# A change to a kernel

A Trainium2 kernel in raw Bass. Each change is traced through the code before it is run; then its result is given, and at the end why.

## The inputs

The reference program's inputs, by name, type and shape:

~~~text
x: float32 [8, 128, 256]
ctx_2048: float32 [8, 128, 256]
L0_attn_w_qkv: float32 [256, 768]
L0_attn_w_o: float32 [256, 256]
L0_xattn_ssm_kernel: float32 [16, 256]
L0_xattn_D: float32 [16]
L0_ffn_w_gate: float32 [1024, 256]
L0_ffn_w_up: float32 [1024, 256]
L0_ffn_w_down: float32 [256, 1024]
L0_ffn_ln_weight: float32 [1024]
L1_attn_Wx: float32 [96, 256]
L1_attn_Wdt: float32 [256, 64]
L1_attn_bdt: float32 [256]
L1_attn_A_log: float32 [256, 16]
L1_attn_D: float32 [256]
L1_xattn_ln_w: float32 [256]
L1_xattn_ln_b: float32 [256]
L1_xattn_wq: float32 [2048, 256]
L1_xattn_wq_scale: float32 []
L1_xattn_q_in_scale: float32 [256]
L1_xattn_wqx: float32 [2048, 256]
L1_xattn_wqx_scale: float32 []
L1_xattn_qx_in_scale: float32 [256]
L1_xattn_wk: float32 [1024, 256]
L1_xattn_wk_scale: float32 []
L1_xattn_k_in_scale: float32 [256]
L1_xattn_wv: float32 [1024, 256]
L1_xattn_wv_scale: float32 []
L1_xattn_v_in_scale: float32 [256]
L1_xattn_w_kv_x: float32 [2048, 256]
L1_xattn_qln_w: float32 [128]
L1_xattn_qln_b: float32 [128]
L1_xattn_kln_w: float32 [128]
L1_xattn_kln_b: float32 [128]
L1_xattn_qxln_w: float32 [128]
L1_xattn_qxln_b: float32 [128]
L1_xattn_kxln_w: float32 [128]
L1_xattn_kxln_b: float32 [128]
L1_xattn_wproj: float32 [256, 4096]
L1_xattn_proj_w_scale: float32 []
L1_xattn_proj_in_scale: float32 []
L1_xattn_proj_smooth: float32 [4096]
L1_ffn_router_w: float32 [16, 256]
L1_ffn_w_gate: float32 [16, 256, 176]
L1_ffn_w_up: float32 [16, 256, 176]
L1_ffn_w_down: float32 [16, 176, 256]
L1_ffn_sh_gate: float32 [256, 704]
L1_ffn_sh_up: float32 [256, 704]
L1_ffn_sh_down: float32 [704, 256]
L1_ffn_sh_gate_w: float32 [256, 1]
~~~

## The kernel

This version passes the check below. Parts that the changes do not touch are left out, as marked.

~~~python
import math
from contextlib import ExitStack
import concourse.bass as bass
from concourse import mybir
ALU = mybir.AluOpType
ACT = mybir.ActivationFunctionType
AX = mybir.AxisListType
F32 = mybir.dt.float32
BF16 = mybir.dt.bfloat16
U16 = mybir.dt.uint16
B, S, D = 8, 128, 256
P = 128
# ... lines 13 to 18 left out
DTR, NST = 64, 16
# ... lines 20 to 23 left out
MC = -(-FM // P)
# ... lines 25 to 32 left out
def wait(eng, sem, n):
    if n > 0:
        eng.wait_ge(sem, n)
# ... lines 36 to 45 left out
    def take(self, shape, dt=F32):
        n = math.prod(shape)
        words = n if dt == F32 else (n + 1) // 2
        ap = self.t[:, self.at:self.at + words]
        self.at += words
        if dt != F32:
            ap = ap.bitcast(dt)
        if len(shape) == 2:
            ap = ap.rearrange("p (a b) -> p a b", b=shape[1])
        if len(shape) == 3:
            ap = ap.rearrange("p (a b c) -> p a b c", b=shape[1], c=shape[2])
        return ap
# ... lines 58 to 75 left out
        self.ps = ctx.enter_context(nc.psum_tensor("ps", [P, 8, 512], F32))
# ... lines 77 to 180 left out
def attention(k):
    a, ps = k.a, k.ps
    A = Arena(k.arena)
# ... lines 184 to 306 left out
    def scalar(act, link):
        def values(b):
            act.wait_ge(qkv_psum, b + 1)
            wait(act, mixed, 2 * (b - 1))
            act.copy(v1[:, b % 2 * NH0:(b % 2 + 1) * NH0, 0:HD0],
                     ps[:, 1, 0:D].rearrange("p (h d) -> p h d", d=HD0)).then_inc(v_ready, 1)
        def turned_qk(b):
            act.wait_ge(qkT_psum, b + 1)
            wait(act, scores, 2 * b)
            act.copy(qkT.rearrange("p (e c) t -> p e (c t)", e=2), ps[:, 2:4, :]).then_inc(qkT_ready, 1)
# ... lines 317 to 320 left out
        def turned_p(b, g):
            act.wait_ge(pT_psum, 2 * b + g + 1)
            wait(act, mixed, 2 * b + g - 1)
            act.copy(pT[:, g * HH:(g + 1) * HH, :].rearrange("p (a h) t -> p a (h t)", a=2),
                     ps[:, 4 + 2 * g:6 + 2 * g, :]).then_inc(pT_ready, 1)
        def turned_mix(b, g):
            act.wait_ge(mixed, 2 * b + g + 1)
            wait(act, backed, 2 * (b - 1) + g + 1)
            act.copy(oU[:, g, :], ps[:, 4 + 2 * g, 0:2 * P]).then_inc(oU_ready, 1)
        def turned_o(b):
            act.wait_ge(oT_psum, b + 1)
            wait(act, out_psum, b)
            act.copy(oT.rearrange("p c t -> p (c t)"), ps[:, 1, D:2 * D]).then_inc(oT_ready, 1)
# ... lines 334 to 486 left out
    a, ps = k.a, k.ps
# ... lines 488 to 491 left out
    A = Arena(k.arena)
# ... lines 493 to 630 left out
def ffn(k):
    a, ps = k.a, k.ps
    A = Arena(k.arena)
# ... lines 634 to 742 left out
    def scalar(act, link):
        def front(b):
            act.wait_ge(xqT_psum, b + 1)
            wait(act, up_psum, b - 1)
            act.copy(xqT[b % 2].rearrange("p c t -> p (c t)"),
# ... lines 748 to 763 left out
        def turned(b):
            act.wait_ge(hqT_psum, b + 1)
            wait(act, down_psum, b - 1)
            act.copy(hqT[b % 2].rearrange("p c t -> p (c t)"),
# ... lines 768 to 780 left out
            if b + 2 < B:
                quantise_x(b + 2)
            if b:
                square(b - 1)
            if b in (3, 5):
                act.wait_ge(sq_done, b)
                k.proj.square(act, 12 + b // 4, k.junk)
                act.wait_ge(k.proj.squared, 13 + b // 4)
        rounded(0)
        rounded(1)
        turned(0)
        square(B - 1)
        for b in range(B):
            if b:
                turned(b)
            if b + 2 < B:
                rounded(b + 2)
    def tensor(pe):
        pe.wait_ge(k.ternary_ready, 3)
        def front(b):
            pe.wait_ge(xq_ready, b + 1)
            wait(pe, silu_ready, b - 1)
            for c in range(KC):
                last = pe.transpose(ps[:, GATE[b % 2], 0:P].bitcast(BF16)[:, c * P:(c + 1) * P],
                                    xq[b % 2][:, c * P:(c + 1) * P], k.ident_bf[:, :])
            last.then_inc(xqT_psum, 1)
        def project(b, w, bank, done):
            for n in range(2):
                for c in range(KC):
                    last = pe.matmul(ps[:, bank + n, :], xqT[b % 2][:, c, :], w[:, c, n * 512:n * 512 + 512],
                                     start=(c == 0), stop=(c == KC - 1))
            last.then_inc(done, 1)
        front(0)
        for b in range(B):
            pe.wait_ge(xqT_ready, b + 1)
            project(b, gate, GATE[b % 2], gate_psum)
            if b == 0:
                pe.wait_ge(k.x_done, 2)
            if b + 1 < B:
                front(b + 1)
            wait(pe, h_raw, b - 1)
            project(b, up, UP[b % 2], up_psum)
        def turn(b):
            pe.wait_ge(hq_ready, b + 1)
            wait(pe, hqT_ready, b - 1)
            for c in range(FC):
                last = pe.transpose(ps[:, 4 + b % 2, :].bitcast(BF16)[:, c * P:(c + 1) * P],
                                    hq[b % 2][:, c * P:(c + 1) * P], k.ident_bf[:, :])
            last.then_inc(hqT_psum, 1)
        turn(0)
        for b in range(B):
            if b + 1 < B:
                turn(b + 1)
            pe.wait_ge(hqT_ready, b + 1)
            if b < 2:
                pe.wait_ge(h_raw, B - 1)
            wait(pe, added, b - 1)
            for c in range(FC):
                last = pe.matmul(ps[:, 6 + b % 2, 0:D], hqT[b % 2][:, c, :], down[:, c, :], start=(c == 0),
                                 stop=(c == FC - 1))
            last.then_inc(down_psum, 1)
    def gpsimd(pool, link):
        def root(n, first, last):
            some = slice(first, last)
            pool.wait_ge(sq_done, last)
            link(pool.tensor_scalar(hms[:, some], ss[:, some], 1.0 / FF, 1e-6, ALU.mult, ALU.add))
            pool.tensor_tensor(hr[:, some], hms[:, some], minus_half[:, some], ALU.pow).then_inc(rms_ready, 1)
        link(pool.memset(minus_half, -0.5))
        pool.wait_ge(lnw_loaded, 16)
        for b in range(B):
            pool.wait_ge(h_raw, b + 1)
            pool.tensor_tensor(h[b], raw[b % 2], lnw, ALU.mult).then_inc(h_ready, 1)
            if b == FIRST:
                root(0, 0, FIRST)
        root(1, FIRST, B)
    return {"sync": sync, "vector": vector, "scalar": scalar, "tensor": tensor, "gpsimd": gpsimd}
def scan(k):
    a, ps = k.a, k.ps
    N = B * S
    A = Arena(k.arena)
# ... lines 861 to 867 stand in the diff
    unsplit = [A.take([k.proj.SPLIT]), k.XN[:, 0:k.proj.SPLIT // D, :].rearrange("p b d -> p (b d)")]
    A = Arena(k.arena, 15080)
    wx = A.take([KC, DTR + 2 * NST])
    bdt, dskip = A.take([KC]), A.take([KC])
    decay = A.take([KC, NST])
    one = A.take([2 * NST])
    assert A.at <= 15360, A.at
    pick = k.skip_bf[:, :]
    wdt = Arena(k.arena, 18432).take([D])
    w = k.proj
    dt_rows = state[1]
    R0, R1 = DTR, DTR + 2 * NST
    K3 = 3 * 2 * NST
    rest = state[0][R0:R1, :]
    high = state[1][R0:R1, 0:N // 2].bitcast(BF16)
    middle = state[1][R0:R1, N // 2:].bitcast(BF16)
    tmp = [read[0], read[1]]
    acc = k.XN.rearrange("p b d -> p (b d)").rearrange("p (c n) -> p c n", c=KC)
    w_loaded = k.sem("sc_w_loaded")
    low_psum = k.sem("sc_low_psum")
    low_ready = k.sem("sc_low_ready")
    dt_psum = k.sem("sc_dt_psum")
    dt_abs = k.sem("sc_dt_abs")
    dt_relu = k.sem("sc_dt_relu")
    dt_log = k.sem("sc_dt_log")
    dt_ready = k.sem("sc_dt_ready")
    acc_ready = k.sem("sc_acc_ready")
    parts_ready = k.sem("sc_parts_ready")
    pick_ready = k.sem("sc_pick_ready")
    b_psum = k.sem("sc_b_psum")
    c_psum = k.sem("sc_c_psum")
    dA_ready = k.sem("sc_dA_ready")
    dBx_ready = k.sem("sc_dBx_ready")
    state_ready = k.sem("sc_state_ready")
    c_taken = k.sem("sc_c_taken")
    read0_ready = k.sem("sc_read0_ready")
    read1_ready = k.sem("sc_read1_ready")
    summed = k.sem("sc_summed")
    out_psum = k.sem("sc_out_psum")
# ... lines 907 to 912 stand in the diff
                         (bdt, a["bdt"].rearrange("p c o -> p (c o)")),
                         (dskip, a["D1"].rearrange("p c o -> p (c o)")),
                         (decay, a["A_log"])):
            sp.dma_start(dst, src).then_inc(w_loaded, 16)
    def vector(dve, link):
        k.norm_vector(dve, link, 6, early=B - 1)
        for t in dA:
            last = dve.memset(t.rearrange("p (b s) -> p b s", s=S)[:, :, 0:1], 0.0)
        link(last)
        k.cross_constants(dve, link)
        def softplus(c):
            dve.wait_ge(dt_log, c + 1)
            dve.wait_ge(dt_relu, c + 1)
            dve.tensor_tensor(dt[:, c, :], dt[:, c, :], tmp[c], ALU.add).then_inc(dt_ready, 1)
        def scaled(c):
            dve.wait_ge(dt_ready, c + 1)
            link(dve.tensor_tensor(dtx[:, c, :], dt[:, c, :], k.XT[:, c, :], ALU.mult))
        dve.wait_ge(low_psum, 2)
        rows = banks(6)[R0:R1, :]
        link(dve.tensor_copy(high, rows))
        link(dve.tensor_tensor(rest, rows, high, ALU.subtract))
        link(dve.tensor_copy(middle, rest))
        dve.tensor_copy(parts[0:2 * NST, :], high)
        dve.tensor_copy(parts[2 * NST:4 * NST, :], middle)
        dve.tensor_tensor(parts[4 * NST:6 * NST, :], rest, middle, ALU.subtract).then_inc(parts_ready, 1)
        for c in range(KC):
            dve.wait_ge(dt_abs, c + 1)
# ... lines 940 to 963 stand in the diff
        dve.scalar_tensor_tensor(acc[:, 0, :], k.XT[:, 0, :], dskip[:, 0:1], banks(4), ALU.mult,
                                 ALU.add).then_inc(acc_ready, 1)
        for j in range(2):
            half = slice(512 * j, 512 * j + 512)
            dve.wait_ge(summed, len(STEPS) + j)
            dve.scalar_tensor_tensor(acc[:, 1, half], k.XT[:, 1, half], dskip[:, 1:2], ps[:, 6 + j, :], ALU.mult,
                                     ALU.add).then_inc(acc_ready, 1)
        for j in range(4):
            if j == 2:
                k.norm_apply(dve, link, 7, k.X, [0])
            dve.wait_ge(out_psum, j + 1)
            last = dve.tensor_tensor(k.X[:, 2 * j:2 * j + 2, :].rearrange("p b d -> p (b d)"),
                                     k.X[:, 2 * j:2 * j + 2, :].rearrange("p b d -> p (b d)"),
                                     ps[:, j, :], ALU.add)
            if j == 0:
                link(last)
                k.norm_stats(dve, link, k.X, [0])
        link(last)
        dve.sem_inc(k.x_done, 1)
    def scalar(act, link):
        k.norm_scalar(act, 6)
        act.wait_ge(w_loaded, 80)
        link(act.activation(decay, decay, ACT.Exp))
        link(act.activation(decay, decay, ACT.Copy, scale=-1.0))
        k.turn_scalar(act, 2)
        for i in range(14, 16):
            w.square(act, i, k.junk)
        for j in range(2):
            act.wait_ge(low_psum, j + 1)
            act.copy(dt_rows[0:DTR, 512 * j:512 * j + 512], ps[0:DTR, 6 + j, :]).then_inc(low_ready, 1)
        for c in range(KC):
            act.wait_ge(dt_psum, c + 1)
            act.activation(tmp[c], banks(2 + 2 * c), ACT.Abs, bias=bdt[:, c:c + 1]).then_inc(dt_abs, 1)
            act.wait_ge(dt_abs, c + 1)
            link(act.activation(tmp[c], tmp[c], ACT.Exp, scale=-1.0))
        for c in range(KC):
            act.activation(tmp[c], tmp[c], ACT.Ln, bias=1.0).then_inc(dt_log, 1)
        for i, (n, c) in enumerate(STEPS):
            if i < 2:
                act.wait_ge(dt_ready, i + 1)
            wait(act, state_ready, i - 1)
            act.activation(dA[i % 2].rearrange("p (b s) -> p b s", s=S)[:, :, 1:],
                           dt[:, c, :].rearrange("p (b s) -> p b s", s=S)[:, :, 1:], ACT.Exp,
                           scale=decay[:, c, n:n + 1]).then_inc(dA_ready, 1)
            if i < len(w.chunks):
                w.split_scalar(act, i, unsplit[i % 2])
# ... lines 1010 to 1016 stand in the diff
        for j in range(2):
            pe.wait_ge(k.xt_ready, 10 + 2 * j)
            for c in range(KC):
                last = pe.matmul(ps[0:R1, 6 + j, :], wx[:, c, :], k.XT[:, c, 512 * j:512 * j + 512], start=(c == 0),
                                 stop=(c == KC - 1))
            last.then_inc(low_psum, 1)
        for c in range(KC):
            for j in range(2):
                if c == 0:
                    pe.wait_ge(low_ready, j + 1)
                last = pe.matmul(ps[:, 2 + 2 * c + j, :], wdt[0:DTR, c * P:(c + 1) * P],
                                 dt_rows[0:DTR, 512 * j:512 * j + 512], start=True, stop=True)
            last.then_inc(dt_psum, 1)
        def spread(n, first, bank, done):
            for j in range(2):
                last = pe.matmul(ps[:, bank + j, :], pick[0:K3, first + n:first + n + 1].broadcast_to([K3, P]), parts[0:K3, 512 * j:512 * j + 512],
                                 start=True, stop=True)
            last.then_inc(done, 1)
        def accumulate(i):
            n, c = STEPS[i]
            pe.wait_ge(read1_ready if c else read0_ready, n + 1)
            for j in range(2):
                last = pe.matmul(ps[:, 4 + 2 * c + j, :], k.ident[:, :], read[i % 2][:, 512 * j:512 * j + 512],
                                 start=(n == 0), stop=(n == NST - 1), skip_group_check=True)
                if i == len(STEPS) - 1:
                    last.then_inc(summed, 1)
            if i < len(STEPS) - 1:
# ... lines 1044 to 1061 stand in the diff
            for c in range(KC):
                last = pe.transpose(ps[:, b // 2, (b % 2) * D + c * P:(b % 2) * D + (c + 1) * P],
                                    acc[:, c, b * S:(b + 1) * S], k.ident[:, :])
            if b % 2:
                last.then_inc(out_psum, 1)
    def gpsimd(pool, link):
        M = 2 * NST
        pool.tensor_tensor(one[0:K3, :], k.ident[0:K3, 0:M], k.ident[0:K3, M:2 * M], ALU.add).then_inc(pick_ready, 1)
        pool.wait_ge(pick_ready, 1)
        pool.tensor_tensor(one[0:K3, :], one[0:K3, :], k.ident[0:K3, 2 * M:3 * M], ALU.add).then_inc(pick_ready, 1)
        pool.wait_ge(pick_ready, 2)
        pool.tensor_copy(pick[0:K3, :], one[0:K3, :]).then_inc(pick_ready, 1)
        w.total_pool(pool, link)
        for i, (n, c) in enumerate(STEPS):
            if i < len(w.chunks):
                w.split_pool(pool, i, unsplit[i % 2])
# ... lines 1078 to 1084 stand in the diff
    ORDER = ("q", "qx", "k", "v")
    COLS = {"q": NQ * HD, "qx": NQ * HD, "k": G * HD, "v": G * HD}
    SPLIT = 1024
    RANGE = 60000.0
    def __init__(self, k):
        self.k = k
        self.base, at = {}, 0
        for m in ("q", "k", "v", "qx"):
            self.base[m] = at
            at += KC * self.COLS[m]
        self.kvx_at = at
        self.ct = k.CT[:, :, :].rearrange("p c n -> p (c n)")
        self.kvx = k.wide[:, at:at + KC * 2 * G * HD].rearrange("p (c n) -> p c n", c=KC)
        self.in_scale = k.sb("in_scale", [P, KC, 4])
        self.w_scale = k.sb("w_scale", [P, 4])
        self.proj_scale = k.sb("proj_scale", [P, 2])
        self.norm2 = k.sb("norm2", [P, 24])
        self.norm2_all = k.sb("norm2_all", [P, 24])
        self.total = k.sb("total", [P, 9])
        self.ranged = k.sb("ranged", [P, 9])
        self.factor = k.sb("factor", [P, KC, 4])
        self.head_mean = k.sb("head_mean", [P, 12, G])
        self.loaded = k.sem("pw_loaded")
        self.proj_loaded = k.sem("pw_proj_loaded")
        self.squared = k.sem("pw_squared")
        self.meaned = k.sem("pw_meaned")
        self.centred = k.sem("pw_centred")
        self.summed = k.sem("pw_summed")
        self.factors_ready = k.sem("pw_factors_ready")
        self.scaled = k.sem("pw_scaled")
        self.split = k.sem("pw_split")
        self.centring = [self.raw(m, c)[:, n:n + G * HD] for m in ("q", "qx", "k") for c in range(KC)
                         for n in range(0, self.COLS[m], G * HD)]
        self.centring += [self.kvx[:, c, 0:G * HD] for c in range(KC)]
        self.chunks = [(k.wide, self.base[m] + c * self.COLS[m] + n, self.factor[:, c, j:j + 1])
                       for j, m in enumerate(self.ORDER) for c in range(KC)
                       for n in range(0, self.COLS[m], self.SPLIT)]
        self.chunks += [(k.wide, n, self.ranged[:, 4:5])
                        for n in range(self.kvx_at, self.kvx_at + KC * 2 * G * HD, self.SPLIT)]
        self.chunks += [(self.ct, n, self.ranged[:, 5:6]) for n in range(0, KC * B * S, self.SPLIT)]
        self.chunks += [(k.side, n, self.ranged[:, 6:7]) for n in range(0, 2 * NQ * D, self.SPLIT)]
    def raw(self, m, c):
        at = self.base[m] + c * self.COLS[m]
        return self.k.wide[:, at:at + self.COLS[m]]
    def parts(self, tensor, at):
        lo = at // self.SPLIT * self.SPLIT
        both = tensor[:, lo:lo + self.SPLIT].bitcast(mybir.dt.float16)
        return both[:, at - lo:self.SPLIT], both[:, self.SPLIT + at - lo:]
    def load(self, sp):
        a = self.k.a
        sp.dma_start(self.in_scale[:, :, :], a["in_scales"]).then_inc(self.loaded, 16)
        sp.dma_start(self.w_scale[:, :], a["w_scales"].broadcast_to([P, 4])).then_inc(self.loaded, 16)
        sp.dma_start(self.proj_scale[:, :], a["proj_scales"].broadcast_to([P, 2])).then_inc(self.loaded, 16)
        for m in self.ORDER:
            w = self.k.wide[:, self.base[m]:self.base[m] + KC * self.COLS[m]].rearrange("p (c n) -> p c n", c=KC)
            sp.dma_start(w, a["w" + m].rearrange("(c p) n -> p c n", p=P)).then_inc(self.loaded, 16)
        sp.dma_start(self.kvx, a["w_kv_x"].rearrange("(c p) n -> p c n", p=P)).then_inc(self.loaded, 16)
    def load_proj(self, sp):
        sp.dma_start(self.k.side[:, :].rearrange("p (c n) -> p c n", n=D),
                     self.k.a["wproj"].rearrange("(c p) n -> p c n", p=P)).then_inc(self.proj_loaded, 16)
    def square(self, act, i, junk):
        if i == 0:
            act.wait_ge(self.centred, 10)
        if i == 8:
            act.wait_ge(self.centred, len(self.centring))
            act.wait_ge(self.k.ctx_loaded, 32)
        if i == 12:
            act.wait_ge(self.proj_loaded, 16)
        wait(act, self.squared, i)
        if i < 8:
            m, c = self.ORDER[i // 2], i % 2
            n = self.COLS[m]
            act.activation(junk[:, 0:n], self.raw(m, c), ACT.Square, scale=self.in_scale[:, c, i // 2:i // 2 + 1],
                           accum_out=self.norm2[:, i:i + 1]).then_inc(self.squared, 1)
        elif i < 12:
            src = self.kvx[:, i % 2, :] if i < 10 else self.k.CT[:, i % 2, :]
            act.activation(junk[:, 0:src.shape[1]], src, ACT.Square,
                           accum_out=self.norm2[:, i:i + 1]).then_inc(self.squared, 1)
        else:
            act.activation(junk, self.k.side[:, 2048 * (i - 12):2048 * (i - 11)], ACT.Square,
# ... lines 1165 to 1176 left out
    def total_pool(self, pool, link):
# ... lines 1178 to 1180 left out
        pool.partition_all_reduce(n2[:, :], self.norm2[:, :], P,
                                  bass.bass_isa.ReduceOp.add).then_inc(self.summed, 1)
        pool.wait_ge(self.summed, 1)
# ... lines 1184 to 1199 left out
    def split_scalar(self, act, i, tmp):
# ... lines 1201 to 1205 left out
        act.mul(tmp, tensor[:, at:at + self.SPLIT], scale).then_inc(self.scaled, 1)
        act.wait_ge(self.scaled, 2 * i + 1)
        act.copy(self.parts(tensor, at)[0], tmp).then_inc(self.scaled, 1)
    def split_pool(self, pool, i, tmp):
        tensor, at, _ = self.chunks[i]
        hi, lo = self.parts(tensor, at)
        pool.wait_ge(self.scaled, 2 * i + 2)
        pool.tensor_tensor(lo, tmp, hi, ALU.subtract).then_inc(self.split, 1)
class Moe:
# ... lines 1215 to 1217 left out
    def __init__(self, k, at):
# ... lines 1219 to 1254 left out
        self.scaled = k.sem("mo_scaled")
# ... lines 1256 to 1270 left out
    def home(self, up, u):
        if not up:
            return self.k.wide, KC * P * u
        for tensor, at, u0, n in self.homes[1:]:
            if u0 <= u < u0 + n:
                return tensor, at + KC * P * (u - u0)
    def chunk(self, v):
        u = self.PAIR * (v // 2)
        tensor, at = self.home(v % 2, u)
        return tensor[:, at:at + self.words(u, self.PAIR)]
    def parts(self, up, u):
        u0 = u // self.PAIR * self.PAIR
        tensor, at = self.home(up, u0)
        n = self.words(u0, self.PAIR)
        both = tensor[:, at:at + n].bitcast(mybir.dt.float16)
# ... lines 1286 to 1339 left out
    def scale(self, dve, v):
# ... lines 1341 to 1346 left out
        dve.tensor_scalar(self.unsplit(v)[:, 0:c.shape[1]], c, self.ranged[:, v % 2:v % 2 + 1], None,
                          ALU.mult).then_inc(self.scaled, 1)
    def high_part(self, act, v):
        c = self.chunk(v)
        n = c.shape[1]
        act.wait_ge(self.scaled, v + 1)
        act.copy(c.bitcast(mybir.dt.float16)[:, 0:n], self.unsplit(v)[:, 0:n]).then_inc(self.high, 1)
# ... lines 1354 to 1356 left out
        both = c.bitcast(mybir.dt.float16)
# ... lines 1358 to 1385 left out
    def take_turned(self, act, h, r, out):
# ... lines 1387 to 1390 left out
        act.copy(self.xT, out).then_inc(self.xt_copied, 1)
        act.copy(self.xhi[h][:, :, 2 * r * S:(2 * r + 2) * S].rearrange("p c (b s) -> p c b s", b=2),
# ... lines 1393 to 1457 left out
def cross(k):
    a, ps, w, moe = k.a, k.ps, k.proj, k.moe
    NG, QH, KH = 4 * B, 8, 4
    BLK = MAXB * HD
    A = Arena(k.arena)
# ... lines 1463 to 1582 left out
    def tensor(pe):
# ... lines 1584 to 1706 left out
        blocks.spread(pe, 0)
# ... lines 1708 to 1710 left out
        blocks.spread(pe, 1)
# ... lines 1712 to 1852 left out
    def scalar(act, link):
# ... lines 1854 to 1896 left out
        def take_pT(g, t):
# ... lines 1898 to 1900 left out
            act.copy(flat(pT[t]), ps[:, 4 + t, :]).then_inc(pT_ready, 1)
# ... lines 1902 to 2001 left out
class Blocks:
    COMB_BANK, OUT_BANK = 6, 4
    def __init__(self, k):
        self.k, self.moe, self.ps = k, k.moe, k.ps
        A = Arena(k.arena, 1920)
# ... lines 2007 to 2034 left out
    def spread(self, pe, n):
        moe, (h, j), m = self.moe, self.order[n], self.rows(n)
        if j == 0:
            pe.wait_ge(moe.combT_ready, 2 * h + 2)
            pe.wait_ge(moe.pick_ready, 3)
        wait(pe, self.gated_ready, n)
        pe.matmul(self.ps[0:m, self.COMB_BANK, :], moe.pick[0:49, j * P:j * P + m], moe.combT[h][0:49], start=True,
                  stop=True).then_inc(self.comb_psum, 1)
# ... lines 2043 to 2079 left out
def experts(k):
    ps, moe, blocks = k.ps, k.moe, k.blocks
    SPARE = ps[:, 7, :]
    N = 2 * MC
    def tensor(pe):
        for n in range(N):
            if n > 2:
                blocks.project(pe, n, 0)
            if n > 1:
                blocks.spread(pe, n)
# ... lines 2090 to 2101 left out
        blocks.lower(pe, N - 1)
    def vector(dve, link):
        for n in range(N):
# ... lines 2105 to 2121 left out
    def scalar(act, link):
# ... lines 2123 to 2125 left out
        for n in range(N):
# ... lines 2127 to 2181 left out
def kernel(**inputs):
# ... lines 2183 to 2190 left out
    arrays = {
# ... lines 2192 to 2197 left out
        "pick": np.repeat(np.concatenate([np.eye(32, NST), np.eye(32, NST), np.eye(NST)]).astype(f32), P, axis=1),
# ... lines 2199 to 2240 left out
~~~

## The check

Each version is built for the chip and then run in the instruction-level simulator with its race detector on. The run must end, and the outputs must be finite and agree with the reference within bounds. A version can fail by a data race, a semaphore race, a deadlock, NaN or inf, wrong values, a read of memory that it has not written, or a refusal by the build. The simulator fills memory that was never written with NaN and refuses most reads of bytes that still belong to an earlier tile.

## Change 1, to the kernel above

~~~diff
--- before.py
+++ after.py
@@ -861,7 +861,7 @@
     dt = A.take([KC, N])
     dtx = A.take([KC, N])
     dA = [A.take([N]) for _ in range(2)]
-    dBx, c_copy = A.take([N]), A.take([N])
+    c_copy = A.take([N])
     state = [A.take([N]) for _ in range(2)]
     read = [A.take([N]) for _ in range(2)]
     parts = A.take([N], BF16)
@@ -907,6 +907,8 @@
     STEPS = [(n, c) for n in range(NST) for c in range(KC)]
     def banks(i):
         return ps[:, i:i + 2, :].rearrange("p a b -> p (a b)")
+    def home(n, c):
+        return 2 * ((n + c) % 2)
     def sync(sp):
         sp.wait_ge(k.x_done, 2)
         for dst, src in ((wx, a["Wx"].rearrange("(c p) n -> p c n", p=P)), (wdt[0:DTR], a["Wdt"]),
@@ -940,24 +942,22 @@
             dve.tensor_scalar(dt[:, c, :], banks(2 + 2 * c), bdt[:, c:c + 1], 0.0, ALU.add,
                               ALU.max).then_inc(dt_relu, 1)
         softplus(0)
+        softplus(1)
         scaled(0)
+        scaled(1)
         for i, (n, c) in enumerate(STEPS):
-            if i == 1:
-                softplus(1)
-                scaled(1)
-            dve.wait_ge(b_psum, n + 1)
-            wait(dve, state_ready, i - 1)
-            product = banks(0) if c else dBx
-            dve.tensor_tensor(product, dtx[:, c, :], banks(0), ALU.mult).then_inc(dBx_ready, 1)
+            product = banks(home(n, c))
+            dve.wait_ge(b_psum, i + 1)
+            dve.tensor_tensor(product, dtx[:, c, :], product, ALU.mult).then_inc(dBx_ready, 1)
             dve.wait_ge(dBx_ready, i + 1)
             dve.wait_ge(dA_ready, i + 1)
             wait(dve, read1_ready if c else read0_ready, n)
             dve.tensor_tensor_scan(state[c], dA[c], product, 0.0, ALU.mult, ALU.add).then_inc(state_ready, 1)
             if c:
                 dve.wait_ge(state_ready, i + 1)
-                dve.wait_ge(c_taken, n + 1)
-                wait(dve, summed, i - 1)
-                dve.tensor_tensor(read[1], state[1], banks(2), ALU.mult).then_inc(read1_ready, 1)
+                dve.wait_ge(c_psum, n + 1)
+                wait(dve, summed, 2 * n - 1)
+                dve.tensor_tensor(read[1], state[1], banks(home(n, 0)), ALU.mult).then_inc(read1_ready, 1)
         dve.wait_ge(k.xt_psum, 12)
         dve.wait_ge(w.split, len(w.chunks))
         dve.wait_ge(summed, len(STEPS) - 1)
@@ -1010,7 +1010,7 @@
             if c:
                 act.wait_ge(c_psum, n + 1)
                 wait(act, read0_ready, n)
-                act.copy(c_copy, banks(2)).then_inc(c_taken, 1)
+                act.copy(c_copy, banks(home(n, 0))).then_inc(c_taken, 1)
     def tensor(pe):
         k.turn_tensor(pe, 3, 2)
         pe.wait_ge(w_loaded, 80)
@@ -1044,18 +1044,24 @@
                 last.then_inc(summed, 1)
         pe.wait_ge(pick_ready, 3)
         pe.wait_ge(parts_ready, 1)
-        spread(0, 0, 0, b_psum)
+        spread(0, 0, home(0, 0), b_psum)
         pe.wait_ge(dt_relu, 2)
-        spread(0, NST, 2, c_psum)
+        spread(0, 0, home(0, 1), b_psum)
         for n in range(NST):
+            if n:
+                accumulate(2 * n - 1)
+            pe.wait_ge(state_ready, 2 * n + 1)
+            spread(n, NST, home(n, 0), c_psum)
+            if n:
+                accumulate(2 * n - 2)
             if n + 1 < NST:
                 pe.wait_ge(state_ready, 2 * n + 2)
-                spread(n + 1, 0, 0, b_psum)
+                spread(n + 1, 0, home(n + 1, 0), b_psum)
                 pe.wait_ge(read1_ready, n + 1)
                 pe.wait_ge(c_taken, n + 1)
-                spread(n + 1, NST, 2, c_psum)
-            accumulate(2 * n)
-            accumulate(2 * n + 1)
+                spread(n + 1, 0, home(n + 1, 1), b_psum)
+        accumulate(len(STEPS) - 2)
+        accumulate(len(STEPS) - 1)
         for b in range(B):
             if b in (0, 4):
                 pe.wait_ge(acc_ready, 2 + b // 4)
@@ -1078,7 +1084,7 @@
             if c == 0:
                 pool.wait_ge(c_taken, n + 1)
                 pool.wait_ge(state_ready, i + 1)
-                wait(pool, summed, i - 1)
+                wait(pool, summed, 2 * n)
                 pool.tensor_tensor(read[0], state[0], c_copy, ALU.mult).then_inc(read0_ready, 1)
     return {"sync": sync, "vector": vector, "scalar": scalar, "tensor": tensor, "gpsimd": gpsimd}
 class Projections:
~~~

### Trace

1. The hunks in order.
- Arena: `dBx` is dropped, so `c_copy`, `state`, `read`, `parts` and `unsplit[0]` move down 1024 words.
- `home(n, c)` is added and gives bank 0 or 2.
- Vector: `softplus(1)` and `scaled(1)` move before the loop. `product` is always `banks(home(n, c))`. `b_psum` is counted per step. The `read[1]` multiply waits on `c_psum` instead of `c_taken`, on `summed` 2n-1, and reads `banks(home(n, 0))`.
- Scalar: `c_copy` reads `banks(home(n, 0))`.
- Tensor: B is spread once per step, C goes to `home(n, 0)`, and the accumulates run in the order 1, 0, 3, 2, ..., 30, 31.
- Pool: the `read[0]` write waits on `summed` 2n.

2. Arena. The words are `dt` 0-2048, `dtx` to 4096, `dA` to 6144, `c_copy` to 7168, `state` to 9216, `read` to 11264, `parts` (bf16, 512 words) to 11776, `unsplit[0]` to 12800. The next arena starts at 15080, so nothing overlaps inside the phase. Could a moved buffer hit one of ffn's that is still read? The first writes to moved buffers (`dt_rows`, `high`) follow `low_psum`, which TensorE raises after all its ffn matmuls; the PSUM page of the Trainium skill says matmuls complete in program order. That covers ffn's matmul operands. Where cross first writes the arena is left out, so nothing is concluded there. No name `dBx` remains in the printed lines.

3. softplus moved. Could it deadlock? `softplus(1)` waits on `dt_log` 2 and `dt_relu` 2. ScalarE issues both Ln activations before its STEPS loop, and both relus are earlier on VectorE. `scaled(1)` waits on `dt_ready` 2. No cycle arises.

4. Banks. For even n: B(n,0) and C(n) use banks 0-1, B(n,1) uses 2-3. For odd n the pairs swap.
- Start: `spread(0, 0, home(0, 0), b_psum)` fills 0-1, giving `b_psum` 1. After `dt_relu` 2, banks 2-3 take B(0,1), giving `b_psum` 2. Banks 2-5 held dt sums; the relus read them after the Abs activations, so both readers are finished.
- n=0: `state_ready` 1 means scan 0 has read its product in 0-1, then C(0) goes there. `state_ready` 2 means scan 1 has left 2-3, then B(1,0) goes there. `read1_ready` 1 and `c_taken` 1 mean both readers of C(0) are done, then B(1,1) goes into 0-1.
- n=1: C(1) enters 2-3 after `state_ready` 3; B(2,0) enters 0-1 after `state_ready` 4; B(2,1) enters 2-3 after `read1_ready` 2 and `c_taken` 2.
- n=15: C(15) enters 2-3 after `state_ready` 31; no further spread follows.
TensorE's overwrites are all ordered after the readers.

5. Is the in-place product legal? `dve.tensor_tensor(product, dtx[:, c, :], product, ALU.mult)` has one PSUM input, one SBUF input and an fp32 PSUM output. The skill's PSUM page permits at most one PSUM tensor input and 4-byte writes, so it is legal. The scan starts after `dBx_ready` i+1, which this multiply raises.

6. `summed` counts. The increments are: acc(1) gives 1, acc(0) 2, acc(3) 3, acc(2) 4. Thus `summed` 2n-1 means acc(2n-1) is done, and 2n means acc(2n-2) is done.
- `read[1]` at n overwrites what acc(2n-1) reads; its wait 2n-1 fits.
- `read[0]` at n overwrites what acc(2n-2) reads; its wait 2n fits.
- The tail: acc(29) gives 29, acc(28) 30, acc(30) 31, acc(31) 32 and 33. VectorE waits on 31 for bank pair 4, then 32 and 33 for banks 6 and 7. All fit. Each accumulate pair still starts with n=0 first, since acc(0) and acc(1) precede acc(2) and acc(3).

7. Deadlock around a middle trip, n=7. TensorE: acc(13) needs `read1_ready` 7; then `state_ready` 15; C(7); acc(12) needs `read0_ready` 7. Pool's `read[0]` for n=6 needs `c_taken` 7, `state_ready` 13 and `summed` 12, all from earlier trips. ScalarE's copy for n=7 needs `c_psum` 8 and `read0_ready` 7. VectorE's step 15 needs `b_psum` 16, issued in TensorE's trip 6. Its multiply needs `c_psum` 8 and `summed` 13, both raised before TensorE waits on `state_ready` 16. Nothing waits on a later event; the counts advance.

8. The removed wait. Before, VectorE had `dve.wait_ge(c_taken, n + 1)` before reading the C banks. Now it has `dve.wait_ge(c_psum, n + 1)`. ScalarE reads the same banks with
`act.wait_ge(c_psum, n + 1)`, `wait(act, read0_ready, n)`, `act.copy(c_copy, banks(home(n, 0)))`.
Does anything else order these two reads? For n=0, VectorE needs `state_ready` 2, `c_psum` 1 and no `summed` wait. None of them follows `c_taken` 1. In the other direction, ScalarE's copy needs `c_psum` 1 and its own earlier work (dA for step 1, a split); none follows `read1_ready` 1. For n=7, VectorE's `summed` 13 follows acc(13), a matter of trip 6, so it says nothing about copy 7. The pair is unordered in every trip.

9. Does read against read matter? Both cover banks 0-1 (or 2-3) on all 128 partitions, so every quadrant coincides. The skill's PSUM page says that ScalarE-read with VectorE-read on one bank and quadrant raises `PSUM_COLLISION`, with wrong data for the readers, and that the guard must be a semaphore. The kernel's own code agrees: `dve.wait_ge(dt_abs, c + 1)` stands before the relu, although that relu writes `dt`, not `tmp`, and only reads the banks that Abs reads. Where two readers do share banks unordered, after `low_psum`, they take partitions 0-63 and 64-95, different quadrants. The removed `c_taken` wait served the same purpose.

10. Could timing keep them apart? C(n) can land while VectorE runs product and scan of step 2n+1, so the copy may often finish early. But ScalarE may be held behind the split of a chunk or `read0_ready` n, and no semaphore guarantees the gap.

11. Weighing. Bank reuse, accumulate order, `summed` counts and the arena hold. The one fault found is the unordered ScalarE and VectorE access to the C banks, first met at n=0. The forecast is a PSUM bank conflict reported by the race detector. The remaining doubt is whether the detector reports two reads that merely may overlap.

Verdict before the run: it fails with a data race (chance of passing: 14 in 100).

### Result

The version failed with a data race.

~~~text
PsumBankConflict: PSUM bank conflict (core 0): DVE READ(ps) and the earlier Activation READ(ps) both use PSUM bank 0, partitions 0-31, and nothing orders them: the earlier instruction is Activation instruction #195 and engine DVE is only synchronized with Activation instructions through #192.
Prior Instruction I-3806 : ACT TensorCopy wait:S[sc_c_psum]>=1 out=[dt.float32@arena_set+6144:[[18688, 128], [1, 1024]]] in=[dt.float32@ps_set:[[4096, 128], [1, 1024]]]  update:S[sc_c_taken]++1
Current Instruction I-851 : DVE TensorTensor wait:S[sc_c_psum]>=1 out=[dt.float32@arena_set+10240:[[18688, 128], [1, 1024]]] in=[dt.float32@arena_set+8192:[[18688, 128], [1, 1024]], dt.float32@ps_set:[[4096, 128], [1, 1024]]] op=AluOpType.mult  update:S[sc_read1_ready]++1
~~~

## Trying a fix

Steps 8 and 9 found it: I-3806 is ScalarE's `c_copy` read and I-851 VectorE's `read[1]` multiply, both waiting only on `sc_c_psum` 1; synchronization stops at #192, before #195. Restoring `c_taken` orders the readers; no other printed pair shows this slip.

~~~diff
--- before.py
+++ after.py
@@ -956,5 +956,5 @@
             if c:
                 dve.wait_ge(state_ready, i + 1)
-                dve.wait_ge(c_psum, n + 1)
+                dve.wait_ge(c_taken, n + 1)
                 wait(dve, summed, 2 * n - 1)
                 dve.tensor_tensor(read[1], state[1], banks(home(n, 0)), ALU.mult).then_inc(read1_ready, 1)
~~~

`c_taken` n+1 is raised by the copy itself, which has waited on `c_psum` n+1, so the multiply follows both the spread and the other reader. No cycle appears: copy n needs C(n), `state_ready` 2n and `read0_ready` n, all independent of multiply n. The counts of `summed` and the bank turns stand. What remains open is a moved arena buffer meeting a left-out line, a smaller risk. Chance of passing: 86 in 100.

The patched version passed the check.

The pass confirms that the restored `c_taken` wait orders the two C readers; the patched version was not run on a chip. The patch cures the fault and takes back one line of the change: VectorE's multiply again waits for ScalarE's copy, and so for what ScalarE issues before it, such as a split. "Waiting only on `sc_c_psum` 1" is too narrow: VectorE also has `dve.wait_ge(state_ready, i + 1)`, which does not follow the copy.

## Why change 1 failed

The rule is in the Trainium skill's page "PSUM — Partial Sum Buffer": two engines may not access one bank and quadrant at once, two reads included. In the passing kernel the same two readers shared `banks(2)`, and the `c_taken` wait put VectorE after ScalarE's copy. The copy has its own `c_psum` wait, so that order also covers the arrival of the data. On a chip an overlap raises `PSUM_COLLISION` and the readers mostly get wrong data (not run).

The trace in hindsight. Steps 8 and 9 decided it: step 8 found the swapped wait and ruled out other orders, and step 9 supplied the read-against-read rule. One detail of step 8 is off: acc(13) is not "a matter of trip 6". With n=7, `accumulate(2 * n - 1)` issues it at the top of trip 7. It still comes before C(7), so it says nothing about copy 7 and the conclusion holds. In step 10, `read0_ready` n cannot hold the copy back once `c_psum` n+1 is raised: scan 2n has already waited on it, and C(n) follows that scan. The split alone can, which is enough for step 10.

The result settles step 11's doubt: the detector reports two reads that nothing orders. The message's offsets 6144, 8192 and 10240 fit step 2's sums for `c_copy`, `state[1]` and `read[1]`. The patched version's pass agrees with steps 3 to 7 under this check. Step 2 left cross's arena use open because those lines are left out, and step 4 did not name the earlier readers of banks 0 and 1.

To carry over. When a change swaps a wait on another reader's completion for a wait on the producer, check whether both readers are on different engines and share a PSUM bank and quadrant. There two reads need an order as well.
